# A change to a kernel

A Trainium2 kernel in raw Bass. Each change is traced through the code before it is run; then its result is given, and at the end why.

## The inputs

From the reference program:

~~~python
kernel_name = 'mk_decoder_preln_d2_seqx_r8_765c23'
~~~

The reference program's inputs, by name, type and shape:

~~~text
x: float32 [16, 64, 128]
ctx_1024: float32 [16, 64, 128]
fside_BxSx4_0: float32 [16, 64, 4]
L0_attn_Wr: float32 [1024, 128]
L0_attn_br: float32 [1024]
L0_attn_Wk: float32 [1024, 128]
L0_attn_bk: float32 [1024]
L0_attn_Wv: float32 [1024, 128]
L0_attn_bv: float32 [1024]
L0_attn_Wo: float32 [128, 1024]
L0_attn_bo: float32 [128]
L0_attn_time_decay: float32 [1024]
L0_attn_U: float32 [1024]
L0_xattn_Wq: float32 [1024, 128]
L0_xattn_bq: float32 [1024]
L0_xattn_Wk: float32 [1024, 128]
L0_xattn_bk: float32 [1024]
L0_xattn_Wv: float32 [1024, 128]
L0_xattn_bv: float32 [1024]
L0_xattn_Wo: float32 [128, 1024]
L0_xattn_bo: float32 [128]
L0_xattn_Wg: float32 [16, 8]
L0_xattn_bg: float32 [16]
L0_ffn_w_gate: float32 [384, 128]
L0_ffn_w_up: float32 [384, 128]
L0_ffn_w_down: float32 [128, 384]
L1_attn_W_qkv: float32 [128, 384]
L1_attn_b_qkv: float32 [384]
L1_xattn_Wq: float32 [128, 16, 8]
L1_xattn_Wk: float32 [128, 16, 8]
L1_xattn_Wv: float32 [128, 16, 8]
L1_xattn_Wo: float32 [16, 8, 128]
L1_ffn_rhs: float32 [128, 128]
~~~

## The kernel

This version passes the check below. Parts that the changes do not touch are left out, as marked.

~~~python
import math
from contextlib import ExitStack
import numpy as np
import concourse.bass as bass
from concourse import mybir
F32 = mybir.dt.float32
BF16 = mybir.dt.bfloat16
ALU = mybir.AluOpType
ACT = mybir.ActivationFunctionType
AX = mybir.AxisListType
P = 128
B, S, D = 16, 64, 128
TOK = B * S
HALF = TOK // 2
TILES = TOK // P
H = 16
NCH = 8
# ... lines 18 to 20 left out
MAGIC = 12582912.0
# ... lines 22 to 29 left out
def offsets(cols):
    at, found = 0, {}
# ... lines 32 to 39 left out
def build_program(nc, xT, ctxT, boxes, rkvo, par_in, const_in, xw_in, ffn_in, l1_in, out, g_scratch):
    with ExitStack() as ctx:
        def sb(name, shape, dt=F32):
            return ctx.enter_context(nc.sbuf_tensor(name, shape, dt))
        def sem(name):
            return ctx.enter_context(nc.semaphore(name))
        pA, pB, pC, pD = (ctx.enter_context(nc.psum_tensor(n, [P, 1024], F32)) for n in ("pA", "pB", "pC", "pD"))
# ... lines 47 to 57 left out
        l1w = sb("l1w", [P, 8 * P])
# ... lines 59 to 61 left out
        small = sb("small", [P, 256])
# ... lines 63 to 67 left out
        def p(name, i=None, n=1):
            a, b = PAR_AT[name]
            return par[:, a:b] if i is None else par[:, bass.ds(a + i, n)]
        ident, mean_w = c("ident"), c("mean")
        def carver(arena):
            at = [0]
            def carve(n):
                at[0] += n
                assert at[0] <= arena.shape[1], at[0]
                return arena[:, at[0] - n:at[0]]
            return carve
        cg = carver(arena_a)
        feat = cg(4096)
        turns = cg(4160)
        g_sb = cg(8192)
        raw_m = g_sb[:, 0:2048]
        box_m = cg(1024)
        cb = carver(arena_b)
        xnp = cb(B * (S + 2)).rearrange("p (b s) -> p b s", b=B)
        x_mix = [xn, xc, sq]
        w_rkv = [cb(384) for _ in range(2)]
# ... lines 89 to 98 stand in the diff
        ca = carver(arena_a)
        k_bd = [ca(NCH * 2 * P).rearrange("p (c s t) -> p c s t", c=NCH, s=2) for _ in range(2)]
        v_bd = [[ca(NCH * 130).rearrange("p (c s d) -> p c s d", c=NCH, s=2) for _ in range(2)] for _ in range(2)]
        q_x = [ca(NCH * P).rearrange("p (c t) -> p c t", c=NCH) for _ in range(2)]
        s_x = [ca(1024) for _ in range(2)]
        pt_x = [ca(1024).rearrange("p (c t) -> p c t", c=NCH) for _ in range(2)]
        on_x = [ca(1024) for _ in range(2)]
        ot_x = [ca(1024).rearrange("p (c t) -> p c t", c=NCH) for _ in range(2)]
# ... lines 107 to 127 left out
        xt = cq(TOK)
        xct = cq(TOK)
        sqt = cq(TOK)
        q8 = cq(TOK // 2).bitcast(BF16)
        q8T = cq(TOK // 2).bitcast(BF16)
        ident16 = sb("ident16", [P, P], BF16)
        rT = cq(P)
        r8T = sb("r8T", [P, P], BF16)
        r8 = sb("r8", [P, P], BF16)
        r_diag = cq(P)
        r_row = cq(P)
        yo = cq(TOK)
# ... lines 140 to 176 left out
        s.g_relu = sem("g_relu")
# ... lines 178 to 189 left out
        s.r_psum = sem("r_psum")
        s.z_done = sem("z_done")
        s.e_done = sem("e_done")
# ... lines 193 to 202 stand in the diff
        s.a_done = sem("a_done")
        s.d_done = sem("d_done")
        s.d_log = sem("d_log")
        s.d_inv = sem("d_inv")
        s.y_done = sem("y_done")
        s.o_acc = sem("o_acc")
# ... lines 209 to 271 left out
        s.t_x = sem("t_x")
        s.t_xs = sem("t_xs")
        s.t_xc = sem("t_xc")
        s.t_sq = sem("t_sq")
        s.t_ss = sem("t_ss")
# ... lines 277 to 283 left out
        s.r_t = sem("r_t")
        s.r_q = sem("r_q")
        s.r_qs = sem("r_qs")
        s.r_dg = sem("r_dg")
        s.r_row_p = sem("r_row_p")
        s.r_row_s = sem("r_row_s")
        w_in = [s.w_in0, s.w_in1]
        wo_in = [s.wo_in0, s.wo_in1]
# ... lines 292 to 297 left out
        def half(t, h):
            return t[:, h * HALF:(h + 1) * HALF]
        def heads(t, n=H):
            return t.rearrange("p (h k) -> p h k", h=n)
        def cols(t, n):
            return t.unsqueeze(2).to_broadcast([t.shape[0], t.shape[1], n])
        def rows(t, n):
            return t.unsqueeze(1).to_broadcast([t.shape[0], n, t.shape[1]])
# ... lines 306 to 332 left out
        def _(sp):
# ... lines 334 to 339 left out
            for j in range(2):
                sp.dma_start(w_rkv[j], rkvo[j, :, 0:384]).then_inc(w_in[j], 16)
                sp.dma_start(w_o[j], rkvo[j, :, 384:512]).then_inc(wo_in[j], 16)
# ... lines 343 to 346 left out
            sp.dma_start(l1w[:], l1_in).then_inc(s.l1_in, 16)
            def weights_rkv(ch, j):
                sp.wait_ge(s.r_psum, 2 * (ch + j) - 2)
                sp.dma_start(w_rkv[j], rkvo[bass.ds(ch + j, 1), :, 0:384].rearrange("o p n -> p (o n)")).then_inc(w_in[j], 16)
            def weights_o(ch, j):
                sp.wait_ge(s.o_acc, 2 * (ch + j) - 2)
                sp.dma_start(w_o[j], rkvo[bass.ds(ch + j, 1), :, 384:512].rearrange("o p n -> p (o n)")).then_inc(wo_in[j], 16)
# ... lines 354 to 366 left out
            sp.dma_start(logg[:, 1:TILES], by_tile[:, 1:TILES]).then_inc(s.g_in, 16)
# ... lines 368 to 371 left out
            sp.wait_ge(s.a_vp, TILES)
            for j in range(2):
                sp.dma_start(xb1[j], ctxT[:, j * P:(j + 1) * P]).then_inc(ctx1_in[j], 16)
            with sp.Fori(2, TILES - 1, 2) as t:
                for j in range(2):
                    sp.wait_ge(s.a_vp, TILES + t + j - 1)
                    sp.dma_start(xb1[j], ctxT[:, bass.ds((t + j) * P, P)]).then_inc(ctx1_in[j], 16)
            for h in range(2):
                sp.wait_ge(s.t_y, h + 1)
                sp.dma_start(out.rearrange("(t p) d -> p t d", p=P)[:, 4 * h:4 * h + 4, :],
                             half(yo, h).rearrange("p (t d) -> p t d", d=D)).then_inc(s.out_out, 16)
            sp.wait_ge(s.out_out, 32)
        @block.tensor
        def _(pe):
            def mm(o, l, r, start=True, stop=True, **kw):
                return nc.tensor.matmul(o, l, r, start=start, stop=stop, **kw)
            def ln_mean(n, h):
                mm(half(pA, h), mean_w, half(x, h)).then_inc(s.ln_mean, 1)
            def ln_var(n, h):
                pe.wait_ge(s.ln_sq, 2 * n + h + 1)
                mm(var_bank(n, h), mean_w, half(sq, h)).then_inc(s.ln_var, 1)
# ... lines 393 to 408 left out
            def x_k(t, u):
                pe.wait_ge(ctx_in[u], 8 * t + 16 - 8 * u)
                for cc in range(NCH):
                    last = mm(pC[:, cc * P:(cc + 1) * P], wk[:, cc * P:(cc + 1) * P], ctx_b[u])
                last.then_inc(s.kx_psum, 1)
            def x_v(t, u):
                pe.wait_ge(s.kx_done, 2 * t + 2)
                for sl in range(2):
                    last = mm(half(pC, sl), ctx_b[u], wv[:, 512 * sl:512 * sl + 512])
                last.then_inc(s.vx_psum, 1)
            def box_product(first, end):
                pe.wait_ge(s.gw_set, 1)
                for n in range(first, end):
# ... lines 422 to 430 stand in the diff
                    if h == 0:
                        pe.wait_ge(w_in[u], 16 * (n_static // 4 + 1) if n_static < 99 else 8 * (ch - u) + 16)
                    if n_static < 2:
                        pe.wait_ge(s.mix_done, 3 * h + 3)
                    else:
                        pe.wait_ge(s.z_done, n - 1)
# ... lines 437 to 443 stand in the diff
                    if n_static == 0:
# ... lines 445 to 469 stand in the diff
            pe.wait_ge(s.x1_done, 1)
            pe.wait_ge(s.z_done, 2 * NCH)
            pe.wait_ge(s.eu_done, 2 * NCH)
            ln_mean(1, 0)
            pe.wait_ge(s.y_done, 2 * NCH)
            mm(half(pD, 1), w_o[1], y_sb[1], start=False, stop=False, skip_group_check=True).then_inc(s.o_acc, 1)
            def x_out_transposed(t, u):
                pe.wait_ge(s.on_done, t + 1)
                for cc in range(NCH):
                    last = nc.tensor.transpose(pB[:, cc * P:(cc + 1) * P], on_x[u][:, cc * P:(cc + 1) * P], ident)
# ... lines 480 to 485 left out
            def xattn(t, u, prev, nxt):
# ... lines 487 to 511 left out
                else:
                    pe.wait_ge(s.w_q, 1)
                    for j in range(9):
                        last = nc.tensor.transpose(pC[:, j * P:(j + 1) * P] if j < 8 else pA[:, 512:640],
                                                   wq_t[:, j * P:(j + 1) * P], ident)
# ... lines 517 to 522 left out
                for b in range(2):
                    for cc in range(NCH):
                        bank, at = o_place(cc)
                        last = mm(bank[64 * b:64 * b + 64, at:at + 130], pt_x[u][:, cc, 64 * b:64 * b + 64],
                                  v_bd[u][b][:, cc, :, :])
# ... lines 528 to 534 stand in the diff
            pe.wait_ge(s.ln_xc, 4)
            pe.wait_ge(s.ln_done, 3)
            x_q(0)
# ... lines 538 to 542 left out
            x_out_transposed(TILES - 1, 1)
            x_wo(TILES - 1, 1)
            pe.wait_ge(s.x2_done, TILES)
            ln_mean(2, 1)
            ln_var(2, 1)
            def spread_max(n):
                pe.wait_ge(s.f_amax, n + 1)
                mm(pD[:, 512:640], mean_w, f_diag).then_inc(s.f_bc, 1)
# ... lines 551 to 571 left out
            def attention(base, cross):
                wq1, wk1, wv1 = ((l1w[:, (3 * cross + i) * P:(3 * cross + i + 1) * P]) for i in range(3))
                def project(t, u, first):
# ... lines 575 to 584 left out
                    mm(pC[:, 640:768], wk1, xb1[u]).then_inc(s.a_qk, 1)
                    mm(pC[:, 0:P], xb1[u], wv1).then_inc(s.a_vp, 1)
                def step(t, u, nxt, now, prev, prev2):
                    v, n = 1 - u, base + t
                    static = isinstance(t, int)
# ... lines 590 to 597 left out
                    if prev2 and cross:
# ... lines 599 to 601 left out
                        nc.tensor.transpose(pD[:, 0:P], on1[u], ident).then_inc(s.a_to, 1)
# ... lines 603 to 620 left out
                    if prev2 and cross:
                        pe.wait_ge(s.a_ot, t - 1)
                        mm(pD[:, P:2 * P], l1w[:, 6 * P:7 * P], ot1[u]).then_inc(s.a_wo, 1)
                    if prev2 and not cross:
# ... lines 625 to 627 left out
                        for d in range(8):
                            last = mm(pD[:, 0:P], c("pick")[:, 7 - d:7 - d + P],
                                      om1[u][:, d, :, :].rearrange("p j h -> p (j h)"), start=d == 0, stop=d == 7)
                        last.then_inc(s.a_to, 1)
                    if now:
                        for b in range(2):
                            pe.wait_ge(s.a_sd, 2 * n + 1 + b)
                            if not static or n >= 1:
                                pe.wait_ge(s.a_pt, 2 * n - 1 + b)
                            for cc in range(4 * b, 4 * b + 4):
# ... lines 638 to 643 stand in the diff
                pe.wait_ge(s.x3_done, 1 + h)
                ln_mean(3, h)
# ... lines 646 to 651 stand in the diff
            pe.wait_ge(s.ln_ln, 8)
            run_steps(pe, step)
            pe.wait_ge(s.a_x, TILES)
            ln_mean(4, 1)
            step, project = attention(TILES, 1)
            pe.wait_ge(s.ln_done, 9)
            project(0, 0, False)
            ln_var(4, 1)
# ... lines 660 to 677 stand in the diff
                for j in range(4):
                    last = nc.tensor.transpose(q_t16[:, j * P:(j + 1) * P], q8[:, (4 * h + j) * P:(4 * h + j + 1) * P],
# ... lines 680 to 686 stand in the diff
                last.then_inc(s.t_mm, 1)
        @block.scalar
        def _(act):
            def ln_square(n, h):
                act.wait_ge(s.ln_xc, 2 * n + h + 1)
                nc.scalar.activation(half(sq, h), half(xc, h), ACT.Square).then_inc(s.ln_sq, 1)
# ... lines 693 to 722 left out
            for h in range(2):
                act.wait_ge(s.box_q, h + 1)
                nc.scalar.activation(side(feat[0:64], h), side(feat[0:64], h), ACT.Abs).then_inc(s.box_abs, 1)
            for h in range(2):
                act.wait_ge(s.box_b1, h + 1)
                nc.scalar.activation(side(feat[0:64], h), side(feat[0:64], h), ACT.Ln).then_inc(s.box_ln, 1)
# ... lines 729 to 733 left out
                nc.scalar.activation(side(feat, h), side(feat, h), ACT.Copy, scale=100.0).then_inc(s.box_f, 1)
            for h in range(2):
                act.wait_ge(s.box_cl, h + 1)
                nc.scalar.activation(side(feat, h), side(feat, h), ACT.Sin, bias=c("phase")).then_inc(s.box_sin, 1)
            nc.scalar.preload_act_table_set(TABLES)
            def log_g(columns):
                act.wait_ge(s.g_relu, 16)
                nc.scalar.activation(g_sb[:, columns], g_sb[:, columns], ACT.Ln, bias=der[:, 28:29]).then_inc(s.g_log, 1)
            act.wait_ge(s.par_set, 5)
            def rwkv(n, ch, h, u, front, back, n_static):
                if front:
                    n1 = n + 1 if isinstance(n, int) else act.to_reg(n + 1)
                    act.wait_ge(s.par_in, 16)
                    act.wait_ge(s.z_done, n1)
                    if n_static >= 2:
                        act.wait_ge(s.sume_done, n - 1)
                    nc.scalar.activation(e_sh[h][:, 1:HALF + 1], z_sb[h], ACT.Exp, bias=p("bk", ch)).then_inc(s.e_done, 1)
# ... lines 751 to 757 stand in the diff
                if back:
                    act.wait_ge(s.d_done, n)
                    nc.scalar.activation(er[1 - h], er[1 - h], ACT.Ln).then_inc(s.d_log, 1)
                    act.wait_ge(s.d_log, n)
                    nc.scalar.activation(er[1 - h], er[1 - h], ACT.Exp, scale=-1.0).then_inc(s.d_inv, 1)
                if front:
                    act.wait_ge(s.par_set, 5)
                    act.wait_ge(s.r_psum, n1)
                    if n_static >= 2:
                        act.wait_ge(s.y_done, n - 1)
                    nc.scalar.activation(er[h], half(pC, h), ACT.Exp, bias=der[:, bass.ds(16 + ch, 1)], scale=-1.0)\
                        .then_inc(s.er_done, 1)
# ... lines 770 to 776 stand in the diff
                if front and n_static > 3:
                    log_g(bass.ds(n * HALF, HALF))
            run_chunks(act, rwkv)
            def x_values(t, u):
                act.wait_ge(s.vx_psum, t + 1)
                for b in range(2):
                    for sl in range(2):
                        nc.scalar.activation(v_bd[u][b][64 * sl:64 * sl + 64, :, sl, 0:64],
                                             pC[64 * b:64 * b + 64, 512 * sl:512 * sl + 512]
                                             .rearrange("p (c d) -> p c d", c=NCH), ACT.Copy).then_inc(s.vx_done, 1)
            def x_out(t, u):
                act.wait_ge(s.to_psum, t + 1)
                nc.scalar.activation(ot_x[u].rearrange("p c t -> p (c t)"), pB[:, :], ACT.Copy).then_inc(s.ot_done, 1)
            def xattn(t, u, prev, nxt):
# ... lines 791 to 793 left out
                nc.scalar.activation(pt_x[u].rearrange("p c t -> p (c t)"), pB[:, :], ACT.Exp).then_inc(s.pt_done, 1)
# ... lines 795 to 809 left out
            nc.scalar.activation(ffn_wT[:, 1024:1152], pA[:, 512:640], ACT.Copy).then_inc(s.w_done, 1)
# ... lines 811 to 823 left out
            for i in range(2):
                nc.scalar.activation(sig[:, 1536 * i:1536 * i + 1536], gate[:, 1536 * i:1536 * i + 1536], ACT.Sigmoid,
                                     scale=small[:, 10:11]).then_inc(s.h_sig, 1)
            nc.scalar.preload_act_table_set(TABLES)
            def attention(base, cross):
                def values(t, u, static_n):
# ... lines 830 to 834 left out
                    for b in range(2):
                        for sl in range(2):
                            nc.scalar.activation(v1[u][b][64 * sl:64 * sl + 64, :, sl, 0:8],
                                                 pC[64 * b:64 * b + 64, 0:P].rearrange("p (c s d) -> p c s d", c=8, s=2)
                                                 [:, :, sl, :], ACT.Copy).then_inc(s.a_v, 1)
                def step(t, u, nxt, now, prev, prev2):
                    v, n = 1 - u, base + t
                    if prev2 and cross:
                        act.wait_ge(s.a_to, n - 1)
# ... lines 844 to 849 stand in the diff
                    if now:
                        for b in range(2):
                            act.wait_ge(s.a_tp, 2 * n + 1 + b)
                            nc.scalar.activation(pt1[u][:, 4 * b:4 * b + 4, :].rearrange("p c t -> p (c t)"), half(pB, b),
# ... lines 854 to 858 left out
            run_steps(act, step)
            ln_square(4, 1)
            step, values = attention(TILES, 1)
# ... lines 862 to 878 stand in the diff
        @block.gpsimd
        def _(pool):
            g = nc.gpsimd
# ... lines 882 to 885 left out
            for h in range(2):
                g.memset(e_sh[h][:, 0:1], 0.0)
                last = g.memset(ev_sh[h][:, 0:1], 0.0)
            last.then_inc(s.consts_set, 1)
            f4 = feat.rearrange("p (b o m) -> p b o m", b=B, o=4)
            m_wh = box_m[64:128].rearrange("p (b m) -> p b m", b=B).unsqueeze(2).to_broadcast([64, B, 4, S])
            n_wh = small_n[64:128, 0:64].rearrange("p (b o) -> p b o", b=B).unsqueeze(3).to_broadcast([64, B, 4, S])
            pool.wait_ge(s.consts_set, 2)
            pool.wait_ge(s.box_wh_ln, 2)
            g.tensor_tensor(f4[64:128], n_wh, m_wh, ALU.subtract).then_inc(s.box_wh, 1)
# ... lines 896 to 905 stand in the diff
            pool.wait_ge(s.g_psum, 16)
            for u in range(2):
                g.memset(k_bd[u].rearrange("p c s t -> p (c s t)"), 0.0).then_inc(s.ones_set, 1)
# ... lines 909 to 918 left out
            g.tensor_tensor(t3, w3, cols(wq_r, BLK), ALU.mult).then_inc(s.w_n, 1)
            pool.wait_ge(s.w_n, 1)
            g.tensor_scalar(wq_t, wq_t, MAGIC, MAGIC, ALU.add, ALU.subtract).then_inc(s.w_r, 1)
# ... lines 922 to 924 left out
            g.tensor_tensor(t3, t3, cols(wq_s, BLK), ALU.mult).then_inc(s.w_q, 1)
# ... lines 926 to 956 left out
        def _(dve):
            v_ = nc.vector
            linked = [0]
            def link(ins):
                linked[0] += 1
                ins.then_inc(s.dve_step, 1)
                dve.wait_ge(s.dve_step, linked[0])
            def ln_centre(n, h):
                dve.wait_ge(s.ln_mean, 2 * n + h + 1)
                v_.tensor_tensor(half(xc, h), half(x, h), half(pA, h), ALU.subtract).then_inc(s.ln_xc, 1)
# ... lines 967 to 1016 left out
            for h in range(2):
                dve.wait_ge(s.box_abs, h + 1)
                v_.tensor_scalar(side(feat[0:64], h), side(feat[0:64], h), 0.001, None, ALU.max).then_inc(s.box_b1, 1)
# ... lines 1020 to 1023 left out
            v_.tensor_scalar(der[:, 24:25], pC[:, 0:1], p("xbo"), None, ALU.add).then_inc(s.bo2_done, 1)
            v_.tensor_scalar(der[:, 26:28], p("bg"), -1e-6, None, ALU.add).then_inc(s.par_set, 1)
            dve.wait_ge(s.const_in, 16)
            v_.tensor_copy(ident16[:], ident).then_inc(s.par_set, 1)
# ... lines 1028 to 1035 left out
            v_.tensor_tensor(turns[:, 0:256].rearrange("p (h q) -> p h q", h=H), cols(p("wg"), 16),
                             rows(c("q_delta"), H), ALU.mult).then_inc(s.gw_set, 1)
            dve.wait_ge(s.par_set, 5)
            t_rem = rows(c("t_rem"), 8)
            def rwkv(n, ch, h, u, front, back, n_static):
                if front:
# ... lines 1042 to 1044 left out
                    v_.scalar_tensor_tensor(z_sb[h].rearrange("p (b s) -> p b s", b=8), t_rem, der[:, bass.ds(ch, 1)],
                                            half(pA, h).rearrange("p (b s) -> p b s", b=8), ALU.mult, ALU.add)\
                        .then_inc(s.z_done, 1)
                if back:
# ... lines 1049 to 1053 left out
                        .then_inc(s.d_done, 1)
                    if not front:
                        dve.wait_ge(s.o_acc, 2 * NCH - 1)
# ... lines 1057 to 1078 stand in the diff
                    dve.wait_ge(s.d_inv, n)
                    dve.wait_ge(s.a_done, n)
                    if n_static >= 3:
                        dve.wait_ge(s.o_acc, n - 2)
                    v_.tensor_tensor(y_sb[1 - h], sum_ev[1 - h], er[1 - h], ALU.mult).then_inc(s.y_done, 1)
# ... lines 1084 to 1086 left out
            dve.wait_ge(s.o_acc, 2 * NCH)
            v_.tensor_scalar(half(x, 1), half(pD, 1), p("bo"), None, ALU.add).then_inc(s.x1_done, 1)
            def x_queries(t, u):
                dve.wait_ge(s.q_psum, t + 1)
                for k in range(2):
                    v_.tensor_tensor(q_x[u][:, 4 * k:4 * k + 4, :], half(pA, k).rearrange("p (c t) -> p c t", c=4),
                                     cols(p("xbq")[:, 4 * k:4 * k + 4], P), ALU.add).then_inc(s.q_done, 1)
            def x_keys(t, u):
                dve.wait_ge(s.kx_psum, t + 1)
                for sl in range(2):
                    r = slice(64 * sl, 64 * sl + 64)
                    v_.tensor_tensor(k_bd[u][r, :, sl, :], pC[r, :].rearrange("p (c t) -> p c t", c=NCH),
                                     cols(p("xbk"), P)[r], ALU.add).then_inc(s.kx_done, 1)
            def x_norm(t, u):
                dve.wait_ge(s.o_psum, t + 1)
                inv = small[:, 64:80]
# ... lines 1103 to 1113 left out
            def x_residual(t):
                dve.wait_ge(s.wo_psum, t + 1)
                xs = x[:, bass.ds(t * P, P)]
                v_.scalar_tensor_tensor(xs, pD[:, 0:P], der[:, 24:25], xs, ALU.add, ALU.add).then_inc(s.x2_done, 1)
            def xattn(t, u, prev, nxt):
# ... lines 1119 to 1126 left out
                v_.tensor_reduce(mx, heads(s_x[u]), axis=AX.X, op=ALU.max).then_inc(s.s_max, 1)
                dve.wait_ge(s.s_max, t + 1)
                v_.tensor_tensor(heads(s_x[u]), heads(s_x[u]), cols(mx, S), ALU.subtract).then_inc(s.s_done, 1)
# ... lines 1130 to 1149 left out
            link(v_.tensor_reduce(wq_s, ffn_w[:].rearrange("p (k i) -> p k i", i=BLK), axis=AX.X, op=ALU.max,
                                  apply_absolute_value=True))
            link(v_.tensor_scalar(wq_s, wq_s, 1.0 / 7.0, 1e-12, ALU.mult, ALU.max))
            v_.reciprocal(wq_r, wq_s).then_inc(s.w_s, 1)
# ... lines 1154 to 1158 left out
            dve.wait_ge(s.x2_done, TILES)
# ... lines 1160 to 1163 left out
            def scale_of(n, parts, factor, base):
                if parts > 1:
                    link(v_.tensor_reduce(small[:, 0:1], small[:, 0:parts], axis=AX.X, op=ALU.max))
                v_.tensor_scalar(f_diag, ident, small[:, 0:1], None, ALU.mult).then_inc(s.f_amax, 1)
                dve.wait_ge(s.f_bc, n + 1)
                sc, inv, use = (small[:, base + i:base + i + 1] for i in range(3))
                link(v_.tensor_reduce(inv, pD[:, 512:640], axis=AX.X, op=ALU.max))
                if factor is None:
                    link(v_.tensor_scalar(sc, inv, 128.0 / QMAX16, 1e-12, ALU.mult, ALU.max))
                    v_.reciprocal(use, sc).then_inc(s.f_rec, 1)
                else:
# ... lines 1175 to 1177 left out
                    v_.tensor_scalar(use, inv, factor, None, ALU.mult).then_inc(s.f_rec, 1)
# ... lines 1179 to 1187 left out
            v_.tensor_scalar(fx, fx, MAGIC, None, ALU.subtract).then_inc(s.f_q3, 1)
# ... lines 1189 to 1196 left out
            v_.tensor_scalar(gate, gate, MAGIC, None, ALU.subtract).then_inc(s.f_q3, 1)
# ... lines 1198 to 1216 left out
            for h in range(2):
                o = g3[:, :, h * HALF:(h + 1) * HALF]
                link(v_.tensor_scalar(o, o, use, MAGIC, ALU.mult, ALU.add))
                v_.tensor_scalar(o, o, MAGIC, s_o, ALU.subtract, ALU.mult).then_inc(s.h_o, 1)
            for h in range(2):
                dve.wait_ge(s.h_psum, 4 * HID + h + 1)
                v_.tensor_tensor(half(x, h), half(x, h), half(pA, h), ALU.add).then_inc(s.x3_done, 1)
            dve.wait_ge(s.x3_done, 2)
            def attention(base, cross):
# ... lines 1226 to 1241 left out
                def step(t, u, nxt, now, prev, prev2):
                    v, n = 1 - u, base + t
                    if now:
                        for b in range(2):
                            mx = small[:, 112 + 8 * b:120 + 8 * b]
                            dve.wait_ge(s.a_s, 2 * n + 1 + b)
                            v_.tensor_reduce(mx, heads(half(pA, b), 8), axis=AX.X, op=ALU.max).then_inc(s.a_max, 1)
# ... lines 1249 to 1253 left out
                    if prev:
                        dve.wait_ge(s.a_o, n)
                        if not isinstance(t, int) or t >= 3:
                            dve.wait_ge(s.a_to, n - 2) if cross else dve.wait_ge(s.a_om, n - 2)
                        o = pD[:, 512:512 + 9 * H].rearrange("p (h d) -> p h d", d=9)
                        inv = small[:, 96:112]
                        v_.reciprocal(inv.unsqueeze(2), o[:, :, 8:9]).then_inc(s.a_oinv, 1)
                        dve.wait_ge(s.a_oinv, n)
                        v_.tensor_tensor(on1[v].rearrange("p (h d) -> p h d", h=H), o[:, :, 0:8], cols(inv, 8),
                                         ALU.mult).then_inc(s.a_on, 1)
                    if prev2:
                        xs = x[:, bass.ds((t - 2) * P, P)]
                        if cross:
                            dve.wait_ge(s.a_wo, t - 1)
                            v_.tensor_tensor(xs, xs, pD[:, P:2 * P], ALU.add).then_inc(s.a_x, 1)
                        else:
                            dve.wait_ge(s.a_to, n - 1)
                            xs = xs.rearrange("p (b h o) -> p b o h", b=2, h=H)
                            v_.tensor_tensor(xs, xs, pD[:, 0:P].rearrange("p (b o h) -> p b o h", b=2, o=4),
# ... lines 1273 to 1279 stand in the diff
            step, queries_keys = attention(0, 0)
            queries_keys(0, 0)
            run_steps(dve, step)
            dve.wait_ge(s.a_x, TILES)
            ln_centre(4, 1)
            step, queries_keys = attention(TILES, 1)
# ... lines 1286 to 1334 stand in the diff
    found = dict(
        ident=np.eye(P),
        mean=np.full((P, P), 1.0 / D),
        t_rem=np.tile(S - 1.0 - np.arange(S), (P, 1)),
        scan_mask=np.tile(np.arange(HALF) % S != 0, (P, 1)),
# ... lines 1340 to 1344 left out
        phase=(q[:, None] // 16 % 2) * (math.pi / 2),
        low=-PI_IN - (q[:, None] // 16 % 2) * (math.pi / 2),
# ... lines 1347 to 1372 left out
        .repeat(2, axis=2).reshape(P, 128),
# ... lines 1374 to 1394 left out
~~~

## The check

Each version is built for the chip and then run in the instruction-level simulator with its race detector on. The run must end, and the outputs must be finite and agree with the reference within bounds. A version can fail by a data race, a semaphore race, a deadlock, NaN or inf, wrong values, a read of memory that it has not written, or a refusal by the build. The simulator fills memory that was never written with NaN and refuses most reads of bytes that still belong to an earlier tile. The race detector takes semaphore waits and drains, with what follows from them, as order. Queue order serves between TensorE's matmuls and transposes, except in the row-tile case below; on another engine it does not order a compute instruction's write after an earlier compute instruction's read, whatever the distance. It also counts as data races, when nothing orders them, two engines on one PSUM bank and 32-partition quadrant, reads included; two matmuls from different row tiles of one tiling mode into one bank and quadrant; and two Pool instructions in which different Q7 cores both read or both write the same 16 partitions, the cores being counted from each operand's start partition. A wait on an engine's compute instruction covers its earlier compute instructions. Most reads of SBUF or PSUM bytes last written under another tensor's name are refused, padding included.

## Change 1, to the kernel above

~~~diff
--- before.py
+++ after.py
@@ -89,10 +89,10 @@
         w_o = [cb(128) for _ in range(2)]
         z_sb = [cb(HALF) for _ in range(2)]
         er = [cb(HALF) for _ in range(2)]
-        eu = [cb(HALF) for _ in range(2)]
-        e_sh = [cb(HALF + 1) for _ in range(2)]
-        ev_sh = [cb(HALF + 1) for _ in range(2)]
-        euv = [cb(HALF) for _ in range(2)]
+        e_eu = [cb(2 * HALF + 1) for _ in range(2)]
+        ev_euv = [cb(2 * HALF + 1) for _ in range(2)]
+        e_sh, eu = ([t[:, 0:HALF + 1] for t in e_eu], [t[:, HALF + 1:] for t in e_eu])
+        ev_sh, euv = ([t[:, 0:HALF + 1] for t in ev_euv], [t[:, HALF + 1:] for t in ev_euv])
         sum_e = [cb(HALF) for _ in range(2)]
         sum_ev = [cb(HALF) for _ in range(2)]
         y_sb = [cb(HALF) for _ in range(2)]
@@ -193,10 +193,8 @@
         s.eu_done = sem("eu_done")
         s.er_done = sem("er_done")
         s.e_clip = sem("e_clip")
-        s.eu_clip = sem("eu_clip")
         s.er_clip = sem("er_clip")
         s.ev_done = sem("ev_done")
-        s.euv_done = sem("euv_done")
         s.sume_done = sem("sume_done")
         s.sumev_done = sem("sumev_done")
         s.b_done = sem("b_done")
@@ -422,9 +420,9 @@
                     cc, j = n // 8, n % 8
                     if n in (0, 4):
                         pe.wait_ge(s.box_sin, 1 + n // 4)
-                    if n >= 2:
-                        pe.wait_ge(s.g_relu, n - 1)
-                    mm(half(pD, n % 2), turns[:, cc * P:(cc + 1) * P], feat[:, j * HALF:(j + 1) * HALF])\
+                    if n >= 1:
+                        pe.wait_ge(s.g_relu, n)
+                    mm(half(pD, 1), turns[:, cc * P:(cc + 1) * P], feat[:, j * HALF:(j + 1) * HALF])\
                         .then_inc(s.g_psum, 1)
             def rwkv(n, ch, h, u, front, back, n_static):
                 if front:
@@ -437,7 +435,7 @@
                         pe.wait_ge(s.eu_done, n - 1)
                     mm(half(pA, h), w_rkv[u][:, 128:256], half(x_mix[1], h)).then_inc(s.k_psum, 1)
                     if n_static >= 2:
-                        pe.wait_ge(s.euv_done, n - 1)
+                        pe.wait_ge(s.ev_done, n - 1)
                     mm(half(pB, h), w_rkv[u][:, 256:384], half(x_mix[2], h)).then_inc(s.v_psum, 1)
                     if n_static >= 2:
                         pe.wait_ge(s.er_done, n - 1)
@@ -445,25 +443,21 @@
                         pe.wait_ge(s.bo2_done, 1)
                     mm(half(pC, h), w_rkv[u][:, 0:128], half(x_mix[0], h)).then_inc(s.r_psum, 1)
                 if n_static == 1:
-                    box_product(0, 6)
+                    box_product(0, 4)
                 if n_static == 2:
-                    box_product(6, 10)
+                    mm(half(pD, 0), ident, half(x, 0), stop=False, skip_group_check=True)
                 if n_static == 3:
-                    box_product(10, 16)
+                    box_product(8, 16)
                     pe.wait_ge(s.g_relu, 16)
-                    for i in range(2):
-                        mm(half(pD, i), ident, half(x, i), stop=False, skip_group_check=True)
-                if n_static == 3:
-                    pe.wait_ge(wo_in[0], 16)
-                    pe.wait_ge(s.y_done, 1)
-                    mm(half(pD, 0), w_o[0], y_sb[0], start=False, stop=False, skip_group_check=True)\
-                        .then_inc(s.o_acc, 1)
-                if n_static >= 3:
+                    mm(half(pD, 1), ident, half(x, 1), stop=False, skip_group_check=True)
+                if n_static >= 2:
                     if h == 0:
                         pe.wait_ge(wo_in[1 - u], 16 * ((n_static - 2) // 4 + 1) if n_static < 99 else 8 * (ch + u))
                     pe.wait_ge(s.y_done, n - 1)
                     mm(half(pD, h), w_o[1 - u], y_sb[h], start=False, stop=False, skip_group_check=True)\
                         .then_inc(s.o_acc, 1)
+                if n_static == 2:
+                    box_product(4, 8)
             run_chunks(pe, rwkv)
             pe.wait_ge(s.er_done, 2 * NCH)
             x_k(0, 0)
@@ -528,7 +522,7 @@
                 last.then_inc(s.o_psum, 1)
             pe.wait_ge(s.x1_done, 2)
             ln_mean(1, 1)
-            pe.wait_ge(s.euv_done, 2 * NCH)
+            pe.wait_ge(s.ev_done, 2 * NCH)
             ln_var(1, 0)
             ln_var(1, 1)
             x_v(0, 0)
@@ -638,6 +632,10 @@
                                 last = nc.tensor.transpose(pB[:, cc * P:(cc + 1) * P], s1[u][:, cc * P:(cc + 1) * P],
                                                            ident)
                             last.then_inc(s.a_tp, 1)
+                    if static and cross and t < 2:
+                        last_weights(t)
+                    if static and cross and t == TILES:
+                        tokens_first(0)
                 return step, project
             pe.wait_ge(s.l1_in, 16)
             for h in range(2):
@@ -646,6 +644,19 @@
             for h in range(2):
                 ln_var(3, h)
             pe.wait_ge(s.ln_done, 7)
+            def tokens_first(h):
+                for j in range(4 * h, 4 * h + 4):
+                    last = nc.tensor.transpose(pA[:, j * P:(j + 1) * P], x[:, j * P:(j + 1) * P], ident)
+                last.then_inc(s.t_x, 1)
+            def last_weights(t):
+                if t == 0:
+                    nc.tensor.transpose(pD[:, 2 * P:3 * P], l1w[:, 7 * P:8 * P], ident).then_inc(s.r_t, 1)
+                else:
+                    pe.wait_ge(s.r_q, 1)
+                    nc.tensor.transpose(pD[:, 3 * P:3 * P + 64].bitcast(BF16), r8T[:], ident16[:]).then_inc(s.r_qs, 1)
+                    pe.wait_ge(s.r_dg, 1)
+                    mm(pD[:, 2 * P:3 * P], mean_w, r_diag).then_inc(s.r_row_p, 1)
+                    pe.wait_ge(s.r_row_s, 1)
             step, project = attention(0, 0)
             project(0, 0, True)
             pe.wait_ge(s.ln_done, 8)
@@ -660,18 +671,8 @@
             pe.wait_ge(s.ln_done, 10)
             pe.wait_ge(s.ln_ln, 10)
             run_steps(pe, step)
-            nc.tensor.transpose(pC[:, 0:P], l1w[:, 7 * P:8 * P], ident).then_inc(s.r_t, 1)
-            pe.wait_ge(s.r_q, 1)
-            r_t16 = pC[:, 128:192].bitcast(BF16)
-            nc.tensor.transpose(r_t16, r8T[:], ident16[:]).then_inc(s.r_qs, 1)
-            pe.wait_ge(s.r_dg, 1)
-            mm(pC[:, 256:384], mean_w, r_diag).then_inc(s.r_row_p, 1)
             pe.wait_ge(s.a_x, 2 * TILES)
-            for h in range(2):
-                for j in range(4):
-                    last = nc.tensor.transpose(pA[:, (4 * h + j) * P:(4 * h + j + 1) * P],
-                                               x[:, (4 * h + j) * P:(4 * h + j + 1) * P], ident)
-                last.then_inc(s.t_x, 1)
+            tokens_first(1)
             for h in range(2):
                 pe.wait_ge(s.t_q3, h + 1)
                 q_t16 = half(pB, h).bitcast(BF16)
@@ -680,7 +681,6 @@
                                                ident16[:])
                 last.then_inc(s.t_qT, 1)
                 pe.wait_ge(s.t_qTs, h + 1)
-                pe.wait_ge(s.r_row_s, 1)
                 for j in range(4):
                     last = mm(pD[:, (4 * h + j) * P:(4 * h + j + 1) * P], q8T[:, (4 * h + j) * P:(4 * h + j + 1) * P],
                               r8[:])
@@ -751,7 +751,7 @@
                     act.wait_ge(s.par_set, 5)
                     act.wait_ge(s.k_psum, n1)
                     if n_static >= 2:
-                        act.wait_ge(s.euv_done, n - 1)
+                        act.wait_ge(s.ev_done, n - 1)
                         act.wait_ge(s.b_done, n - 1)
                     nc.scalar.activation(eu[h], half(pA, h), ACT.Exp, bias=der[:, bass.ds(8 + ch, 1)])\
                         .then_inc(s.eu_done, 1)
@@ -770,7 +770,7 @@
                 if n_static < 4:
                     for k in range(4 * n_static, 4 * n_static + 4):
                         act.wait_ge(s.g_psum, k + 1)
-                        nc.scalar.activation(g_sb[:, k * HALF:(k + 1) * HALF], half(pD, k % 2), ACT.Relu,
+                        nc.scalar.activation(g_sb[:, k * HALF:(k + 1) * HALF], half(pD, 1), ACT.Relu,
                                              bias=der[:, 26 + k // 8:27 + k // 8]).then_inc(s.g_relu, 1)
                 if n_static == 3:
                     log_g(slice(0, 2048))
@@ -844,6 +844,9 @@
                         nc.scalar.activation(ot1[u], pD[:, 0:P], ACT.Copy).then_inc(s.a_ot, 1)
                     if nxt:
                         values(t + 1, v, base + t + 1 if isinstance(t, int) else None)
+                    if isinstance(t, int) and t == TILES and cross:
+                        act.wait_ge(s.t_x, 1)
+                        nc.scalar.activation(half(xt, 0), half(pA, 0), ACT.Copy).then_inc(s.t_xs, 1)
                     if isinstance(t, int) and t == TILES + 1 and not cross:
                         ln_square(4, 0)
                         ln_rstd(4, 0)
@@ -862,17 +865,18 @@
             values(0, 0, TILES)
             ln_rstd(4, 1)
             run_steps(act, step)
-            for h in range(2):
-                act.wait_ge(s.t_x, h + 1)
-                nc.scalar.activation(half(xt, h), half(pA, h), ACT.Copy).then_inc(s.t_xs, 1)
-            for h in range(2):
+            def rstd_of_tokens(h):
+                st = small[:, 128 + 8 * h:132 + 8 * h]
                 act.wait_ge(s.t_xc, h + 1)
                 nc.scalar.activation(half(sqt, h), half(xct, h), ACT.Square).then_inc(s.t_sq, 1)
                 act.wait_ge(s.t_ss, h + 1)
-                st = small[:, 128 + 8 * h:132 + 8 * h]
                 nc.scalar.activation(st, st, ACT.Ln, bias=eps[:], scale=1.0 / D).then_inc(s.t_ln, 1)
                 act.wait_ge(s.t_ln, h + 1)
                 nc.scalar.activation(st, st, ACT.Exp, scale=-0.5).then_inc(s.t_rs, 1)
+            rstd_of_tokens(0)
+            act.wait_ge(s.t_x, 2)
+            nc.scalar.activation(half(xt, 1), half(pA, 1), ACT.Copy).then_inc(s.t_xs, 1)
+            rstd_of_tokens(1)
             for h in range(2):
                 act.wait_ge(s.t_qT, h + 1)
                 nc.scalar.activation(half(q8T, h), half(pB, h).bitcast(BF16)[:, 0:HALF], ACT.Copy).then_inc(s.t_qTs, 1)
@@ -896,10 +900,10 @@
             def rwkv(n, ch, h, u, front, back, n_static):
                 if not front:
                     return
-                pool.wait_ge(s.eu_clip, n + 1)
+                pool.wait_ge(s.e_clip, n + 1)
                 pool.wait_ge(s.sume_done, n + 1)
                 g.tensor_tensor(sum_e[h], sum_e[h], eu[h], ALU.add).then_inc(s.b_done, 1)
-                pool.wait_ge(s.euv_done, n + 1)
+                pool.wait_ge(s.ev_done, n + 1)
                 pool.wait_ge(s.sumev_done, n + 1)
                 g.tensor_tensor(sum_ev[h], sum_ev[h], euv[h], ALU.add).then_inc(s.a_done, 1)
             run_chunks(pool, rwkv)
@@ -1057,22 +1061,19 @@
                         v_.tensor_scalar(half(x, 0), half(pD, 0), p("bo"), None, ALU.add).then_inc(s.x1_done, 1)
                 if front:
                     dve.wait_ge(s.e_done, n + 1)
-                    e = e_sh[h][:, 1:HALF + 1]
-                    v_.tensor_scalar(e, e, math.exp(-20.0), math.exp(10.0), ALU.max, ALU.min).then_inc(s.e_clip, 1)
+                    dve.wait_ge(s.eu_done, n + 1)
+                    both = e_eu[h][:, 1:]
+                    v_.tensor_scalar(both, both, math.exp(-20.0), math.exp(10.0), ALU.max, ALU.min).then_inc(s.e_clip, 1)
                     dve.wait_ge(s.v_psum, n + 1)
                     dve.wait_ge(s.e_clip, n + 1)
-                    v_.scalar_tensor_tensor(ev_sh[h][:, 1:HALF + 1], half(pB, h), p("bv", ch), e, ALU.add, ALU.mult)\
+                    if n_static >= 2:
+                        dve.wait_ge(s.a_done, n - 1)
+                    v_.scalar_tensor_tensor(ev_euv[h][:, 1:].rearrange("p (a t) -> p a t", a=2), rows(half(pB, h), 2),
+                                            p("bv", ch), both.rearrange("p (a t) -> p a t", a=2), ALU.add, ALU.mult)\
                         .then_inc(s.ev_done, 1)
                     v_.tensor_tensor_scan(sum_e[h], e_sh[h][:, 0:HALF], c("scan_mask"), 0.0, ALU.add, ALU.mult)\
                         .then_inc(s.sume_done, 1)
                     dve.wait_ge(s.ev_done, n + 1)
-                    if n_static >= 2:
-                        dve.wait_ge(s.a_done, n - 1)
-                    dve.wait_ge(s.eu_done, n + 1)
-                    v_.tensor_scalar(eu[h], eu[h], math.exp(-20.0), math.exp(10.0), ALU.max, ALU.min).then_inc(s.eu_clip, 1)
-                    dve.wait_ge(s.eu_clip, n + 1)
-                    v_.scalar_tensor_tensor(euv[h], half(pB, h), p("bv", ch), eu[h], ALU.add, ALU.mult)\
-                        .then_inc(s.euv_done, 1)
                     v_.tensor_tensor_scan(sum_ev[h], ev_sh[h][:, 0:HALF], c("scan_mask"), 0.0, ALU.add, ALU.mult)\
                         .then_inc(s.sumev_done, 1)
                 if back:
@@ -1273,7 +1274,38 @@
                                              ALU.add).then_inc(s.a_x, 1)
                     if isinstance(t, int) and not cross and t >= TILES:
                         ln_centre(4, 0) if t == TILES else ln_scale(4, 0)
+                    if isinstance(t, int) and cross and t < 2:
+                        last_weights(t)
+                    if isinstance(t, int) and cross and t == TILES:
+                        centre_tokens(0)
                 return step, queries_keys
+            def last_weights(t):
+                if t == 0:
+                    ra, inv, wide = (small[:, i:i + 1] for i in (160, 161, 162))
+                    dve.wait_ge(s.r_t, 1)
+                    link(v_.tensor_copy(rT, pD[:, 2 * P:3 * P]))
+                    link(v_.tensor_reduce(ra, rT, axis=AX.X, op=ALU.max, apply_absolute_value=True))
+                    link(v_.tensor_scalar(ra, ra, 1e-12, 1.0 / 127.0, ALU.max, ALU.mult))
+                    link(v_.reciprocal(inv, ra))
+                    link(v_.tensor_scalar(wide, ra, 128.0, None, ALU.mult))
+                    link(v_.tensor_scalar(rT, rT, inv, MAGIC, ALU.mult, ALU.add))
+                    v_.tensor_scalar(r_diag, ident, wide, None, ALU.mult).then_inc(s.r_dg, 1)
+                    link(v_.tensor_scalar(rT, rT, MAGIC, 127.0, ALU.subtract, ALU.min))
+                    v_.tensor_scalar(r8T[:], rT, -127.0, None, ALU.max).then_inc(s.r_q, 1)
+                else:
+                    dve.wait_ge(s.r_qs, 1)
+                    dve.wait_ge(s.r_row_p, 1)
+                    v_.tensor_copy(r8[:], pD[:, 3 * P:3 * P + 64].bitcast(BF16))
+                    v_.tensor_copy(r_row, pD[:, 2 * P:3 * P]).then_inc(s.r_row_s, 1)
+            def tiles4(t, h):
+                return half(t, h).rearrange("p (t d) -> p t d", d=D)
+            def centre_tokens(h):
+                mu = small[:, 192 + 8 * h:196 + 8 * h]
+                dve.wait_ge(s.t_xs, h + 1)
+                link(v_.tensor_reduce(mu, tiles4(xt, h), axis=AX.X, op=ALU.add))
+                link(v_.tensor_scalar(mu, mu, 1.0 / D, None, ALU.mult))
+                v_.tensor_tensor(tiles4(xct, h), tiles4(xt, h), cols(mu, D), ALU.subtract).then_inc(s.t_xc, 1)
+                dve.wait_ge(s.t_xc, h + 1)
             layer_norm(3)
             x_h = x[:].rearrange("p (b h o) -> p b h o", b=B, h=H)
             link(v_.tensor_tensor(x_h, x_h, p("abv").unsqueeze(1).unsqueeze(3).to_broadcast([P, B, H, 4]), ALU.add))
@@ -1286,49 +1318,29 @@
             queries_keys(0, 0)
             ln_scale(4, 1)
             run_steps(dve, step)
-            dve.wait_ge(s.r_t, 1)
-            ra = small[:, 160:161]
-            link(v_.tensor_copy(rT, pC[:, 0:P]))
-            link(v_.tensor_reduce(ra, rT, axis=AX.X, op=ALU.max, apply_absolute_value=True))
-            link(v_.tensor_scalar(ra, ra, 1e-12, 1.0 / 127.0, ALU.max, ALU.mult))
-            link(v_.reciprocal(small[:, 161:162], ra))
-            link(v_.tensor_scalar(small[:, 162:163], ra, 128.0, None, ALU.mult))
-            link(v_.tensor_scalar(rT, rT, small[:, 161:162], MAGIC, ALU.mult, ALU.add))
-            v_.tensor_scalar(r_diag, ident, small[:, 162:163], None, ALU.mult).then_inc(s.r_dg, 1)
-            link(v_.tensor_scalar(rT, rT, MAGIC, 127.0, ALU.subtract, ALU.min))
-            v_.tensor_scalar(r8T[:], rT, -127.0, None, ALU.max).then_inc(s.r_q, 1)
-            dve.wait_ge(s.r_qs, 1)
-            dve.wait_ge(s.r_row_p, 1)
-            v_.tensor_copy(r8[:], pC[:, 128:192].bitcast(BF16))
-            v_.tensor_copy(r_row, pC[:, 256:384]).then_inc(s.r_row_s, 1)
-            def tiles4(t, h):
-                return half(t, h).rearrange("p (t d) -> p t d", d=D)
-            for h in range(2):
-                dve.wait_ge(s.t_xs, h + 1)
-                mu = small[:, 192 + 8 * h:196 + 8 * h]
-                link(v_.tensor_reduce(mu, tiles4(xt, h), axis=AX.X, op=ALU.add))
-                link(v_.tensor_scalar(mu, mu, 1.0 / D, None, ALU.mult))
-                v_.tensor_tensor(tiles4(xct, h), tiles4(xt, h), cols(mu, D), ALU.subtract).then_inc(s.t_xc, 1)
+            centre_tokens(1)
             for h in range(2):
                 st = small[:, 128 + 8 * h:132 + 8 * h]
                 am = small[:, 208 + 8 * h:212 + 8 * h]
                 inv = small[:, 224 + 8 * h:228 + 8 * h]
+                link(v_.tensor_reduce(am, tiles4(xct, h), axis=AX.X, op=ALU.max, apply_absolute_value=True))
                 dve.wait_ge(s.t_sq, h + 1)
                 v_.tensor_reduce(st, tiles4(sqt, h), axis=AX.X, op=ALU.add).then_inc(s.t_ss, 1)
                 dve.wait_ge(s.t_rs, h + 1)
-                link(v_.tensor_tensor(tiles4(xct, h), tiles4(xct, h), cols(st, D), ALU.mult))
-                link(v_.tensor_reduce(am, tiles4(xct, h), axis=AX.X, op=ALU.max, apply_absolute_value=True))
+                link(v_.tensor_tensor(am, am, st, ALU.mult))
                 link(v_.tensor_scalar(am, am, 1e-12, 1.0 / 127.0, ALU.max, ALU.mult))
                 link(v_.reciprocal(inv, am))
+                link(v_.tensor_tensor(inv, inv, st, ALU.mult))
                 link(v_.tensor_tensor(tiles4(xct, h), tiles4(xct, h), cols(inv, D), ALU.mult))
                 link(v_.tensor_scalar(half(xct, h), half(xct, h), MAGIC, MAGIC, ALU.add, ALU.subtract))
                 v_.tensor_scalar(half(q8, h), half(xct, h), 127.0, -127.0, ALU.min, ALU.max).then_inc(s.t_q3, 1)
-            dve.wait_ge(s.r_row_s, 1)
-            for h in range(2):
-                am = small[:, 208 + 8 * h:212 + 8 * h]
+            for h in range(2):
                 dve.wait_ge(s.t_mm, h + 1)
-                link(v_.tensor_tensor(tiles4(yo, h), tiles4(pD, h), cols(am, D), ALU.mult))
-                link(v_.tensor_tensor(tiles4(yo, h), tiles4(yo, h), rows(r_row, 4), ALU.mult))
+                for j in range(4 * h, 4 * h + 4):
+                    tile = slice(j * P, (j + 1) * P)
+                    at = 208 + 8 * h + j % 4
+                    last = v_.scalar_tensor_tensor(yo[:, tile], pD[:, tile], small[:, at:at + 1], r_row, ALU.mult, ALU.mult)
+                link(last)
                 v_.tensor_tensor(half(yo, h), half(yo, h), half(xt, h), ALU.add).then_inc(s.t_y, 1)
 def constants():
     q = np.arange(P)
~~~

### Trace

1. Hunks in order.
 - Arena: `eu`/`e_sh` become views of `e_eu` (1025 columns each), and `ev_sh`/`euv` views of `ev_euv`. Before: 2·512+4·513+2·512 = 4100 columns; after: 4·1025 = 4100.
 - Semaphores `eu_clip` and `euv_done` go.
 - PE: box products use only `half(pD, 1)`, in order 0-3 (n=1), 4-7 (n=2), 8-15 (n=3). The residual seed of pD half 0 moves to n=2, and output products start at n=2.
 - PE: `ev_done` replaces `euv_done` in three kinds of wait.
 - PE: `last_weights` runs in cross steps 0 and 1 (pD bank 0), `tokens_first(0)` in cross step 8 (pA half 0), and `tokens_first(1)` after the steps.
 - ACT: relu reads pD half 1; the first token copy moves into step 8; then comes `rstd_of_tokens`.
 - Pool: waits renamed.
 - DVE: merged clip and merged value product; `last_weights`; `centre_tokens(0)` in step 8 and `centre_tokens(1)` after the steps; a changed tail.

2. Shapes. `both = e_eu[h][:, 1:]` covers columns 1..1024: 512 of `e_sh` and 512 of `eu`. Column 0, the zero set by Pool's `memset`, is outside the clip. The product reads `rows(half(pB, h), 2)` as [P,2,512], against an equal SBUF view. One tensor input is from PSUM, which VectorE allows. Legal.

3. Does the merged clip race with ACT or Pool? DVE waits `e_done` and `eu_done` at n+1. For n≥2 ACT writes `e_sh` after `sume_done` n-1, and `eu` after `ev_done` n-1 and `b_done` n-1, so every reader from two steps earlier is covered. The write of `ev_euv` follows `dve.wait_ge(s.a_done, n - 1)`; Pool's add had itself waited for `sumev_done` n-1, so the scan's read of `ev_sh` is included. The scans' overwrites of `sum_e` and `sum_ev` come after the self-wait on `e_clip` n+1, which covers the earlier `y` and `d` reads. Ordered.

4. Pool adds `eu` after `e_clip` and `sume_done`, and `euv` after `ev_done` and `sumev_done`. Both merged producers carry those increments.

5. Can the box schedule stall? ACT n=0 needs g_psum 4, and PE n=1 supplies 0-3, each after the previous relu. ACT n=1 needs 5..8. PE n=2 first waits `y_done` 1, which DVE makes at n=1 from `d_inv` 1. ACT makes `d_inv` 1 before its n=1 relus. PE then runs 4-7. PE n=3's front needs `er_done` 2, again made before those relus. Products 8-15 meet ACT n=2 and n=3, whose fronts depend on `k_psum` 3 and 4, already issued. No cycle here.

6. Do the output counts agree? At n=2, h=0, u=1: w_o[0] after wo_in[0] ≥ 16, y_sb[0], o_acc 1. At n=3: y_sb[1], o_acc 2. Step n therefore ends with n-1, from n=3 on as before; DVE's n=3 wait for o_acc 1 is met by PE n=2. The seed opens a group in bank 0 while box products start in bank 1; the Trainium skill's PSUM page limits the clearing by a first matmul to the bank it writes, so the pending sum survives.

7. `last_weights`. PE step 0 writes pD[:,256:384]; DVE copies it after `r_t` and releases through `r_q`. PE step 1 waits `r_q` before touching bank 0 again, then waits `r_row_s` 1 before step 2 could write `pD[:, 0:P]`. DVE reads after both `r_qs` and `r_row_p`. Step 0 begins after the self-attention residual, by the printed `a_x, TILES` wait. `run_steps` is left out, so the static status of t=0 and t=1 is not shown; the first-step flags fit it.

8. `tokens_first(0)` at t=8: pA half 0 was last read by DVE for step 7's scores, and PE's step 7 waits for `a_sd`. The residual of tiles 0-3 is older than what step 8's `a_ot` chain depends on, although the `a_on` wait is in left-out lines. ACT then copies to `xt` (t_xs = 1), and DVE centres (t_xc = 1). Nothing PE needs in step 9 depends on later token work.

9. After the steps, ACT order is:
 - `rstd_of_tokens(0)`: `act.wait_ge(s.t_xc, h + 1)` with 1, met; Square, t_sq = 1; then `act.wait_ge(s.t_ss, h + 1)` with 1; Ln; Exp.
 - only then `act.wait_ge(s.t_x, 2)` and the copy of half 1, with `.then_inc(s.t_xs, 1)`, making t_xs = 2.

 Who raises t_ss to 1? Its printed increment is in DVE's tail loop: `v_.tensor_reduce(st, tiles4(sqt, h), ...).then_inc(s.t_ss, 1)`.

10. DVE order after `run_steps(dve, step)` is `centre_tokens(1)` first. Its wait is `dve.wait_ge(s.t_xs, h + 1)` with h=1, so t_xs ≥ 2. The loop that makes t_ss stands after it. At that moment t_xs is 1, from the copy in ACT's step 8.

 Is there another source for the second t_xs? The removed ACT loop copied both halves before any rstd work; the new text has one copy in step 8 and one after `rstd_of_tokens(0)`. Neither `centre_tokens(0)` nor the steps raise t_ss.

11. Hence ACT holds at t_ss ≥ 1 with 0, and DVE at t_xs ≥ 2 with 1. Each awaited increment lies behind the other's wait in an in-order queue; the PSUM page calls the ScalarE and VectorE queues strict FIFO. PE gets through `tokens_first(1)` (t_x = 2) and then stands at `t_q3` ≥ 1, which DVE never reaches. SP waits for `t_y` 1. No timing avoids this.

12. Remaining tail. `am` is the maximum of the centred tokens, multiplied by st; since st is positive this equals the old scaling up to rounding, and inv·st restores the quantising factor. The `scalar_tensor_tensor` takes pD from PSUM, a [P,1] scalar and `r_row` from SBUF: legal. None of it past t_sq is executed.

13. Weighing: the rwkv rework is closed by its counts, and the hidden `run_steps` and arena carving leave small doubts. The cycle between `act.wait_ge(s.t_ss, 1)` and `dve.wait_ge(s.t_xs, 2)` is certain on every schedule. The forecast is a deadlock in the last token stage.

Verdict before the run: it deadlocks (chance of passing: 3 in 100).

### Result

The version deadlocked.

~~~text
DeadlockException: Deadlock detected!
simulate(): machine quiescent with 49 timeline(s) still parked — deadlock:
  core 0 I-1582: parked on SemWait { wait: SyncWait { sync_type: semaphore, id: 237, ant_name: Some("t_q3"), wait_mode: sem_ge_imm, wait_value: Some(1), wait_reg: None }, receive_overhead_ns: 29 }
  core 0 I-183: parked on SemWait { wait: SyncWait { sync_type: semaphore, id: 241, ant_name: Some("t_y"), wait_mode: sem_ge_imm, wait_value: Some(1), wait_reg: None }, receive_overhead_ns: 0 }
~~~

## Trying a fix

Steps 9 to 11 found it. The two printed timelines of the 49 fit step 11: PE waits `t_q3` at 1 and SP waits `t_y` at 1, both downstream of the ACT–DVE cycle. The half-1 copy must precede `rstd_of_tokens(0)`; DVE's order then stands.

~~~diff
--- before.py
+++ after.py
@@ -874,7 +874,7 @@
                 act.wait_ge(s.t_ln, h + 1)
                 nc.scalar.activation(st, st, ACT.Exp, scale=-0.5).then_inc(s.t_rs, 1)
-            rstd_of_tokens(0)
             act.wait_ge(s.t_x, 2)
             nc.scalar.activation(half(xt, 1), half(pA, 1), ACT.Copy).then_inc(s.t_xs, 1)
+            rstd_of_tokens(0)
             rstd_of_tokens(1)
             for h in range(2):
~~~

`t_x` 2 needs only PE after the residuals, so the copy gives `t_xs` 2 and `centre_tokens(1)` ends. DVE's loop then meets ACT in order at `t_sq`, `t_ss` and `t_rs`, first for half 0, then for half 1. No count or buffer changes. The remaining risk is what the deadlock hid: the tail's later reads and the final values, including the reassociated quantising factor. Later linked waits cover the earlier write of `r_row`, so a pass is likely. Chance of passing: 88 in 100.

The patched version passed the check.

The passing run confirms the diagnosis in this check; the patched version was not run on a chip. The patch cures the cycle. It gives up half 0's Square and `rstd_of_tokens(0)` ahead of `t_x` 2, and keeps `tokens_first(0)` and `centre_tokens(0)` in step 8. "must precede" is too strong: with ACT's order kept, `centre_tokens(1)` could follow half 0's pass in DVE's tail loop.

## Why change 1 failed

The deciding rule is in-order execution of ACT and DVE, strict FIFO on the Trainium skill's PSUM page; the crossed order is in the code. Before the change ACT copied both halves before any Square, and DVE centred both before its first sum of squares, so no wait crossed. A chip would hang too: the hang page lists unsatisfiable semaphore waits as a usual cause.

The trace in hindsight. The forecast of a deadlock was right, and steps 9 to 11 decided it. One count in step 1 is false, without bearing on the verdict: PE has two waits renamed to `ev_done`, for `n - 1` and for `2 * NCH`; the other two renamed waits are ACT's for `n - 1` and Pool's for `n + 1`. PE parked at `t_q3` also shows that the box products, early output products and `last_weights` of steps 5 to 7 did not stop it earlier. Their values, and the tail of step 12, were first compared when the patched version ran, and passed. Step 8's ordering of the residual rests on a left-out `a_on` wait, and step 7's first-step flags on the hidden `run_steps`. The trace named no second fault, and the run of the patched version showed none.

To carry over. When work on in-order engines is reordered to overlap, write out each engine's wait and increment order across the seam. Check that the waits close no cycle, in which each wait needs an increment queued behind the next one; one wait on an increment behind another engine's wait is harmless if that other wait can be met.
